# A change to a kernel

A Trainium2 kernel in raw Bass. Each change is traced through the code before it is run; then its result is given, and at the end why.

## The inputs

From the reference program:

~~~python
kernel_name = 'mk_conv_attn_hybrid_d4_conv_nchw256_r4_ad93f4'
~~~

The reference program's inputs, by name, type and shape:

~~~text
x: float32 [8, 64, 16, 16]
L0_conv_w_qkv: float32 [192, 64, 1, 1]
L0_conv_w_dw: float32 [192, 1, 5, 5]
L0_conv_w_pw: float32 [192, 8, 1, 1]
L0_conv_w_proj: float32 [64, 128, 1, 1]
L0_conv_bn_gamma: float32 [64]
L0_conv_bn_beta: float32 [64]
L0_conv_bn_mean: float32 [64]
L0_conv_bn_var: float32 [64]
L1_conv_weight: float32 [64, 64, 3, 3]
L2_attn_Wcq: float32 [64, 24]
L2_attn_q_norm_w: float32 [24]
L2_attn_Wq_nope: float32 [24, 512]
L2_attn_Wq_rope: float32 [24, 256]
L2_attn_Wckv: float32 [64, 32]
L2_attn_kv_norm_w: float32 [32]
L2_attn_Wk_nope: float32 [32, 512]
L2_attn_Wv: float32 [32, 512]
L2_attn_Wk_rope: float32 [64, 16]
L2_attn_W_imp: float32 [64, 1]
L2_attn_Wsel_k: float32 [64, 768]
L2_attn_Wsel_v: float32 [64, 512]
L2_attn_Wwin_k: float32 [64, 768]
L2_attn_Wwin_v: float32 [64, 512]
L2_attn_Wgate: float32 [64, 3]
L2_attn_Wproj: float32 [512, 64]
L2_ffn_router_w: float32 [8, 64]
L2_ffn_w1: float32 [8, 64, 64]
L2_ffn_b1: float32 [8, 64]
L2_ffn_w2: float32 [8, 64, 64]
L2_ffn_b2: float32 [8, 64]
L3_attn_w_qkv: float32 [64, 384]
L3_attn_w_out: float32 [128, 64]
L3_attn_b_out: float32 [64]
L3_ffn_Wr: float32 [64, 8]
L3_ffn_br: float32 [8]
L3_ffn_W1: float32 [8, 64, 128]
L3_ffn_b1: float32 [8, 128]
L3_ffn_W2: float32 [8, 128, 64]
L3_ffn_b2: float32 [8, 64]
L3_ffn_gamma: float32 [64]
L3_ffn_beta: float32 [64]
~~~

## The kernel

This version passes the check below. Parts that the changes do not touch are left out, as marked.

~~~python
from contextlib import ExitStack
import numpy as np
import concourse.bass as bass
from concourse import mybir
ALU = mybir.AluOpType
ACT = mybir.ActivationFunctionType
AX = mybir.AxisListType
F32 = mybir.dt.float32
BF16 = mybir.dt.bfloat16
P = 128
B, C, H, W = 8, 64, 16, 16
T = H * W
NT = T // P
PITCH = 20
HEADS, NOPE, ROPE, VDIM = 16, 32, 16, 32
CQ, CKV = 24, 32
HD = NOPE + ROPE
KEEP, WINDOW = 128, 32
NEG = -1.0e9
E, DE = 8, 64
# ... lines 21 to 42 left out
    at, out = 0, {}
# ... lines 44 to 47 left out
def build(nc, x_in, prep_in, early_in, late_in, masks_in, final_in, y_out):
    ctx = ExitStack()
    with ctx:
        def sb(name, shape, dt=F32):
            return ctx.enter_context(nc.sbuf_tensor(name, shape, dt))
        sems = {}
        def S(name):
            if name not in sems:
                sems[name] = ctx.enter_context(nc.semaphore("s_" + name))
            return sems[name]
# ... lines 58 to 61 left out
        late = sb("late", [P, ln])
# ... lines 63 to 66 left out
        kwT = sb("kwT", [P, HEADS, T])
        prep = pr[:, 1, :, :].rearrange("p a n -> p (a n)")[:, 0:pn]
        masks32 = kwT[:, :, :].rearrange("p h t -> p (h t)")[:, 0:mn]
        final = kwT[:, :, :].rearrange("p h t -> p (h t)")[:, 0:fn]
        def cst(name):
            for table, tile in ((eo, early), (lo, late), (mo, masks), (po, prep), (fo, final)):
                if name in table:
                    a, n = table[name]
                    return tile[:, a:a + n]
        ident, identb = cst("ident"), cst("identb")
# ... lines 77 to 81 left out
        f1 = cst("f1").rearrange("p (e m) -> p e m", e=E)
        f2 = cst("f2").rearrange("p (e m) -> p e m", e=E)
# ... lines 84 to 95 left out
        half = sb("half", [P, 1])
# ... lines 97 to 104 stand in the diff
        mv2 = sb("mv2", [P, 2, 2])
        gv2 = sb("gv2", [P, 2])
        mv = sb("mv", [P, 2, 2])
# ... lines 108 to 121 stand in the diff
        xnT = sb("xnT", [P, T])
# ... lines 123 to 126 left out
        cn = sb("cn", [P, NT, 64])
        cnT = sb("cnT", [P, T])
        gl = sb("gl", [P, BR])
        gs = sb("gs", [P, 8])
        gate = sb("gate", [P, BR])
        all_gates = sb("all_gates", [P, B, BR])
        k1n = sb("k1n", [P, T])
        k1h = sb("k1h", [P, T])
        cnH = sb("cnH", [P, T])
        xnH = sb("xnH", [P, T])
        selH = sb("selH", [P, KEEP])
        xp = sb("xp", [P, NT, C])
        xpT = sb("xpT", [P, T])
# ... lines 140 to 145 left out
        selT = sb("selT", [P, KEEP])
        k1T = sb("k1T", [P, T])
        qT = sb("qT", [P, HEADS, T])
        ksT = sb("ksT", [P, HEADS, KEEP])
        k1b = sb("k1b", [P, T], BF16)
        qb = sb("qb", [P, 2, 2, T], BF16)
        kwb = sb("kwb", [P, 2, 2, T], BF16)
        ksb = sb("ksb", [P, 2, 2, KEEP], BF16)
        v1 = sb("v1", [P, NT, HEADS * VDIM])
        vw = sb("vw", [P, NT, HEADS * VDIM])
        vs = sb("vs", [P, HEADS * VDIM])
        mx = sb("mx", [P, NT, HB])
        mh = sb("mh", [P, NT, P], BF16)
# ... lines 159 to 167 left out
        c8 = sb("c8", [P, NT, 8])
# ... lines 169 to 183 left out
        x4 = sb("x4", [P, NT, C])
        x4T = sb("x4T", [P, T])
        all_t4 = sb("all_t4", [P, B, NT, C])
        all_x4 = sb("all_x4", [P, B, NT, C])
        xbar = sb("xbar", [P, B])
        lr = sb("lr", [P, E])
        rw = sb("rw", [P, E])
        rt = sb("rt", [P, 12])
        load = sb("load", [P, E])
        r8 = sb("r8", [P, E, E])
        r8b = sb("r8b", [P, E, E])
# ... lines 195 to 207 stand in the diff
        PV = bank("pv")
        heads = [bank("heads0"), bank("heads1")]
        SA, SB_, SC = bank("side_a"), bank("side_b"), bank("side_c")
        def window(i, dy, dx):
            return img[i][:, dy:dy + H, dx:dx + W]
        PAIRS = HEADS // 2
        PAIR_UNITS = 7
        VALUES = [("v1", 0), ("v1", 1), ("vw", 0), ("vw", 1), ("vs", 0)]
        UNITS = PAIR_UNITS * PAIRS + len(VALUES) + 1
        MAX_OUT = {"max0": (0, HEADS, 2, P), "max1": (HB, HEADS, 1, T), "max2": (2 * HEADS, 2 * HEADS, 2, P),
                   "max3": (HB + 2 * HEADS, HEADS, 1, BAND)}
        MAX_PARTS = {"max0": [(0, 0, 0, 0, P), (0, 1, 2 * P, 0, P)], "max1": [(1, 0, 0, 0, T)],
# ... lines 220 to 234 stand in the diff
                value = (kind, k) in VALUES
                unit_plan.append((r_, HEAD_UNITS + unit_at if value else unit_at - len(VALUES), kind, k))
                unit_at += 1
        unit_plan = [[u[1:] for u in unit_plan if u[0] == r_] for r_ in range(ROUNDS)]
        assert unit_at == UNITS
        def starts(image, n):
            return n >= 0 or type(image) is not int or image > 0
        block = ctx.enter_context(nc.Block())
        def run(eng, step):
# ... lines 244 to 248 left out
            step(None, B - 1, B - 2, B - 3)
            step(None, None, B - 1, B - 2)
            step(None, None, None, B - 1)
# ... lines 252 to 275 stand in the diff
            sp.dma_start(early[:, :], early_in).then_inc(S("early"), 16)
            sp.dma_start(late[:, :], late_in).then_inc(S("late"), 16)
            sp.dma_start(masks32, masks_in).then_inc(S("masks"), 16)
            with sp.Fori(0, B) as b:
                sp.wait_ge(S("x_free"), b + 1)
                for half_ in range(2):
# ... lines 282 to 291 stand in the diff
            pool.wait_ge(S("half"), 1)
# ... lines 293 to 313 left out
            def back(n, image):
                yield from idle(4)
                for t in range(NT):
                    pool.wait_ge(S("y_biased"), image * NT + t + 1)
                    nc.gpsimd.tensor_tensor(yb[:, t, :, :], yb[:, t, :, :],
                                            comb[:, t, :].unsqueeze(2).broadcast_to((P, E, C)), ALU.mult)\
                        .then_inc(S("y_weighted"), 1)
                yield
# ... lines 322 to 328 stand in the diff
                def side():
                    if fresh is not None:
                        yield from front(fresh + 1)
                    elif prev is not None:
                        yield from idle(OUT_ROUND + 1)
                    if prev is not None:
                        yield from back(prev + 1, prev)
                def add_branches(of, g):
                    pool.wait_ge(S("branch_out"), of * 12 + 3 * g + 3)
                    if g == 0 and starts(of, -1):
                        pool.wait_ge(S("attn_out"), of)
                    nc.gpsimd.tensor_tensor(oT[:, g, :], ob[:, g % 2, 0, :], ob[:, g % 2, 1, :], ALU.add)\
                        .then_inc(S("pool_add"), 1)
                    pool.wait_ge(S("pool_add"), of * 4 + g + 1)
# ... lines 343 to 356 stand in the diff
        @block.tensor
        def _(pe):
            wide = [ring[0], ring[1], heads[0], heads[1]]
# ... lines 360 to 371 left out
            pe.wait_ge(S("late"), 16)
# ... lines 373 to 483 left out
            def back(n, image):
# ... lines 485 to 513 left out
                pe.matmul(SA[:, 0:T], cst("q3"), xpT[:, :], start=True, stop=True)
                for t in range(NT):
# ... lines 516 to 522 stand in the diff
                    m = pe.matmul(SA[:, 0:P], kvf[:, t, P:2 * P], kvf[:, t, 0:P], start=(t == 0),
# ... lines 524 to 539 left out
                m.then_inc(S("token_mean"), 1)
                yield
            def step(fresh, nxt, image, prev):
                def side():
                    if fresh is not None:
                        yield from front(fresh + 1)
                    elif prev is not None:
                        yield from idle(OUT_ROUND + 1)
                    if prev is not None:
                        yield from back(prev + 1, prev)
                def units(of, u, kind, k):
                    dst = heads[u % 2]
# ... lines 552 to 558 stand in the diff
                                          start=True, stop=True)
                    elif kind == "kw":
# ... lines 561 to 567 left out
                    elif kind == "turn":
                        after(of + 1, "mh_ready")
                        pe.sem_inc(S("pe_gap"), 1)
# ... lines 571 to 573 left out
                    elif kind[0] == "v":
                        src = {"v1": cnH, "vw": xnH, "vs": selH}[kind]
                        m = pe.matmul(dst[:, :], src[:, k * P:(k + 1) * P], cst("w_v1" if kind == "v1" else "w_v"),
# ... lines 577 to 589 stand in the diff
                                                  start=False, stop=True)
                                elif br == 2:
                                    m = pe.matmul(out, identb, cst("band_s" if qt == 0 else "band_s1"),
                                                  start=False, stop=True)
                    m.then_inc(S("unit_full"), 1)
                def fold(out, br, h, q_, nq, stop):
                    r = br * HEADS + h
                    return pe.matmul(out, pick[:, r:r + 1].broadcast_to((P, P)), mT[:, q_:q_ + nq],
                                     start=False, stop=stop)
# ... lines 599 to 604 stand in the diff
                    if t >= 2 or starts(image, -1):
# ... lines 606 to 666 left out
                def main(r):
                    if r < SCORE_UNITS:
                        scores(r)
# ... lines 670 to 716 stand in the diff
                for name in names:
                    act.wait_ge(S(name), n)
            def front(n, image):
# ... lines 720 to 727 left out
                act.activation(vtok[:, :, C:P], kv_tok(SA, C), ACT.Copy).then_inc(S("kv_ready"), 1)
# ... lines 729 to 732 left out
                act.activation(xnT[0:C, :], SA[0:C, 0:T], ACT.Copy).then_inc(S("xnT1"), 1)
# ... lines 734 to 755 left out
            def back(n, image):
                yield
                after(n, "xn2_turned")
                act.activation(xpT[0:C, :], SB_[0:C, 0:T], ACT.Copy).then_inc(S("xnT2"), 1)
                yield
                after(n, "logit_max")
                for t in range(NT):
                    act.activation(pe8[:, t, :], SA[:, t * E:(t + 1) * E], ACT.Exp, bias=c8[:, t, 1:2],
                                   accum_out=c8[:, t, 2:3]).then_inc(S("logit_exp"), 1)
                yield
                for u in range(2):
                    act.wait_ge(S("hidden"), image * 2 + u + 1)
                    for i in range(2):
                        a = act.activation(hm[:, 2 * u + i, :], (SC, SB_)[u][:, i * T:(i + 1) * T], ACT.Gelu,
                                           bias=cst("b1")[:, 2 * u + i:2 * u + i + 1])
                a.then_inc(S("gelu1"), 1)
                yield from idle(4)
                after(n, "xn3_turned")
                act.activation(xpT[0:C, :], SB_[0:C, 0:T], ACT.Copy).then_inc(S("xnT3"), 1)
# ... lines 775 to 781 stand in the diff
                act.wait_ge(S("xbar_kept"), n)
                act.sem_inc(S("sc_free"), 1)
                yield
            def step(fresh, nxt, image, prev):
                def side():
                    if fresh is not None:
                        yield from front(fresh + 1, fresh)
                    elif prev is not None:
                        yield from idle(OUT_ROUND + 1)
                    if prev is not None:
                        yield from back(prev + 1, prev)
                def units(of, u, kind, k):
# ... lines 794 to 805 stand in the diff
                        act.wait_ge(S("unit_free"), of * UNITS + u)
                        if kind == "turn":
                            if image is not None:
                                act.wait_ge(S("scores"), image * SCORE_UNITS + SCORE_UNITS)
                            act.activation(mT[:, :], heads[u % 2][:, 0:P].bitcast(BF16), ACT.Copy)\
# ... lines 811 to 816 stand in the diff
                            dst = {"v1": v1[:, k, :], "vw": vw[:, k, :], "vs": vs[:, :]}[kind]
                            act.activation(dst, heads[u % 2][:, :], ACT.Copy).then_inc(S("unit_free"), 1)
                def main(r):
                    if r == 0:
                        act.wait_ge(S("handed"), image * 5 + 5)
                        if starts(image, -1):
                            act.wait_ge(S("scores"), image * SCORE_UNITS)
                        act.activation(k1T[:, :], k1h[:, :], ACT.Copy).then_inc(S("k1T_taken"), 1)
                    if r < SCORE_UNITS:
                        hp, i = r // 4, r % 4
                        g = hp // 2
                        if hp % 2 == 0 and i == 0 and (g >= 2 or starts(image, -1)):
                            act.wait_ge(S("weighed"), image * 12 + 3 * (g - 1))
                        w = 2 * BAND if i == 3 else 512
# ... lines 831 to 863 stand in the diff
            count = [0]
            def link(ins):
                count[0] += 1
                ins.then_inc(S("dve_chain"), 1)
                dve.wait_ge(S("dve_chain"), count[0])
# ... lines 869 to 875 stand in the diff
            link(V.memset(vtok[:, :, P:P + 1], 1.0))
            dve.sem_inc(S("x_free"), 1)
            dve.wait_ge(S("prep"), 16)
            dve.wait_ge(S("early"), 16)
            V.tensor_tensor(scaled[:, :, :], cst("wi_kv").unsqueeze(1).broadcast_to((P, 26, C)),
                            dw_kv.unsqueeze(2).broadcast_to((P, 26, C)), ALU.mult).then_inc(S("scaled"), 1)
# ... lines 882 to 888 left out
            V.tensor_scalar(bnc[:, 0:1], bn[:, 3:4], 1e-5, None, ALU.add).then_inc(S("bn_var"), 1)
# ... lines 890 to 909 left out
            def tok(src):
                return src[:, 0:NT * C].rearrange("p (t c) -> p t c", t=NT)
# ... lines 912 to 936 left out
            def layer_stats(t, st_, mv_, which):
                for i in range(NT):
                    a = V.bn_stats(st_[:, i, :], t[:, i, :])
                link(a)
                for i in range(NT):
                    a = V.bn_aggr(mv_[:, i, :], st_[:, i, :])
                link(a)
                V.tensor_scalar(mv_[:, :, 1], mv_[:, :, 1], 1e-5, None, ALU.add).then_inc(S(f"ln{which}_var"), 1)
            def layer_apply(n, t, mv_, gv_, out, which):
                after(n, f"ln{which}_rstd")
                for i in range(NT):
                    a = V.tensor_scalar(out[:, i, :], t[:, i, :], mv_[:, i, 0:1], gv_[:, i:i + 1],
                                        ALU.subtract, ALU.mult)
                if which < 5:
                    a.then_inc(S(f"xn{which}"), 1)
                else:
                    link(a)
            def front(n, image):
                dve.wait_ge(S("x_loaded"), image * 32 + 32)
                group_stats(xin, 1)
# ... lines 957 to 962 stand in the diff
# ... lines 963 to 965 left out
                V.tensor_copy(kv1[:, :], SA[:, 0:T]).then_inc(S("kv1_copied"), 1)
# ... lines 967 to 976 left out
                V.tensor_tensor(o0[:, :], SA[:, 0:T], rec0[:, :], ALU.mult).then_inc(S("o0_ready"), 1)
# ... lines 978 to 1044 left out
                V.tensor_copy(k1n[32:64, :], cnT[32:64, :]).then_inc(S("k1n"), 1)
# ... lines 1046 to 1058 left out
            def back(n, image):
# ... lines 1060 to 1111 left out
                link(V.tensor_tensor(kq, k3, k3, ALU.mult))
# ... lines 1113 to 1119 stand in the diff
                V.tensor_tensor(kq, k3, bc(2), ALU.mult).then_inc(S("kv3_normed"), 1)
# ... lines 1121 to 1137 left out
            def step(fresh, nxt, image, prev):
                restart()
                def side():
                    if fresh is not None:
                        yield from front(fresh + 1, fresh)
                    elif prev is not None:
                        yield from idle(OUT_ROUND + 1)
                    if prev is not None:
                        yield from back(prev + 1, prev)
                def units(of, u, kind, k):
                    mx_flat = mx[:, :, :].rearrange("p t c -> p (t c)")
# ... lines 1149 to 1158 stand in the diff
                        dve.sem_inc(S("heads_ready"), 1)
                    elif kind in MAX_PARTS:
                        dve.wait_ge(S("unit_full"), of * UNITS + u + 1)
                        first, apart, parts, keys = MAX_OUT[kind]
                        a = V.tensor_reduce(mx_flat[:, first:first + parts * apart]
                                            .rearrange("p (a b) -> p a b", a=parts)[:, :, 2 * k:2 * k + 2],
# ... lines 1165 to 1171 stand in the diff
                                                   in1=mh[:, :, 0:HB], op0=ALU.mult, op1=ALU.subtract)\
                                .then_inc(S("mh_ready"), 1)
                def branch(of, u):
                    g, br = u // 3, u % 3
                    dve.wait_ge(S("weighed"), of * 12 + u + 1)
                    if br == 0 and (g >= 2 or starts(of, -1)):
                        dve.wait_ge(S("o_summed"), of * 4 + g - 1)
                    link(V.reciprocal(rden[:, :], PV[:, T:2 * T]))
                    V.scalar_tensor_tensor(out=ob[:, g % 2, br, :], in0=PV[:, 0:T], scalar=gate[:, br:br + 1],
# ... lines 1181 to 1188 stand in the diff
                    if r == OUT_ROUND:
                        if starts(image, -1):
                            dve.wait_ge(S("branch_out"), image * 12)
# ... lines 1192 to 1204 stand in the diff
            link(V.tensor_reduce(rt[R, 0:1], lr[R, :], AX.X, ALU.max))
            V.tensor_scalar(rt[R, 1:2], rt[R, 0:1], -1.0, None, ALU.mult).then_inc(S("route_max"), 1)
            dve.wait_ge(S("route_exp"), 1)
            link(V.reciprocal(rt[R, 3:4], rt[R, 2:3]))
            V.tensor_scalar(rw[R, :], rw[R, :], rt[R, 3:4], None, ALU.mult).then_inc(S("route1"), 1)
            dve.wait_ge(S("route_load"), 1)
# ... lines 1211 to 1217 left out
            V.tensor_scalar(rt[R, 5:6], rt[R, 4:5], -1.0, None, ALU.mult).then_inc(S("route_max"), 1)
            dve.wait_ge(S("route_exp"), 2)
# ... lines 1220 to 1230 left out
            V.tensor_scalar(rt[R, 9:10], rt[R, 8:9], -1.0, None, ALU.mult).then_inc(S("route_max"), 1)
            dve.wait_ge(S("route_exp"), 3)
            link(V.tensor_tensor(rw[R, :], rw[R, :], load[R, :], ALU.mult))
            link(V.tensor_reduce(rt[R, 10:11], rw[R, :], AX.X, ALU.add))
            link(V.reciprocal(rt[R, 11:12], rt[R, 10:11]))
            link(V.tensor_scalar(rw[R, :], rw[R, :], rt[R, 11:12], float(T), ALU.mult, ALU.mult))
# ... lines 1237 to 1263 stand in the diff
    k = {}
    k["ident"] = (i == j).astype(f)
# ... lines 1266 to 1270 left out
    key = np.arange(T)[None, :]
# ... lines 1272 to 1295 left out
    at = 0
# ... lines 1297 to 1307 left out
    order = np.arange(192).reshape(8, 3, 8).transpose(1, 0, 2).reshape(192)
# ... lines 1309 to 1384 left out
def kernel(**inputs):
# ... lines 1386 to 1390 left out
    args = [nc.dram_tensor("in_" + k, v.shape, mybir.dt.from_np(v.dtype), kind="ExternalInput").ap()
            for k, v in arrays.items()]
    args.append(nc.dram_tensor("y", (B, C, T), F32, kind="ExternalOutput").ap())
# ... lines 1394 to 1396 left out
~~~

## The check

Each version is built for the chip and then run in the instruction-level simulator with its race detector on. The run must end, and the outputs must be finite and agree with the reference within bounds. A version can fail by a data race, a semaphore race, a deadlock, NaN or inf, wrong values, a read of memory that it has not written, or a refusal by the build. The simulator fills memory that was never written with NaN and refuses most reads of bytes that still belong to an earlier tile.

## Change 1, to the kernel above

~~~diff
--- before.py
+++ after.py
@@ -97,8 +97,9 @@
         onesk = sb("onesk", [P, 32])
         meank = sb("meank", [P, P])
         xin = sb("xin", [P, T])
-        xs = sb("xs", [P, T])
-        xg = sb("xg", [P, T])
+        keep5 = sb("keep5", [P, 5, T])
+        xs, xg, kv1, q0, o0 = [keep5[:, i, :] for i in range(5)]
+        kept = [keep5[:, 0:2, :], keep5[:, 2:4, :], keep5[:, 4, :].rearrange("p (h t) -> p h t", h=2)]
         img = [sb(f"img{i}", [P, PITCH, PITCH]) for i in range(2)]
         st = sb("st", [P, 2, 6])
         st2 = sb("st2", [P, 2, 6])
@@ -108,14 +109,11 @@
         gm = sb("gm", [P, 2])
         gv = sb("gv", [P, 2])
         gt = sb("gt", [P, 2])
-        kv1 = sb("kv1", [P, T])
-        q0 = sb("q0", [P, T])
         ktok = sb("ktok", [P, NT, P])
         vtok = sb("vtok", [P, NT, P + 1])
         kvm = sb("kvm", [P, P])
         ksm = sb("ksm", [P, P])
         den0, rec0 = xg, kv1
-        o0 = sb("o0", [P, T])
         x1 = sb("x1", [P, T])
         t1n = sb("t1n", [P, NT, C])
         xn = sb("xn", [P, NT, C])
@@ -195,13 +193,14 @@
         wd = sb("wd", [P, B, E])
         wdiag = sb("wdiag", [P, B, E])
         ksf = ksT[:, :, :].rearrange("p h t -> p (h t)")
-        x4c = ksf[:, 0:T]
-        w2s = ksf[:, T:T + E * C].rearrange("p (e c) -> p e c", e=E)
-        fb2s = sb("fb2s", [P, C])
-        hf = qT[:, 0:E, :]
+        x4c = [ksf[:, i * T:(i + 1) * T] for i in range(2)]
+        w2s = [ksf[:, 2 * T + i * E * C:2 * T + (i + 1) * E * C].rearrange("p (e c) -> p e c", e=E) for i in range(2)]
+        fb2s = [sb(f"fb2s{i}", [P, C]) for i in range(2)]
+        hf = [qT[:, i * E:(i + 1) * E, :] for i in range(2)]
+        x4s = [x4, xp]
         obf = ob[:, :, :, :].rearrange("p g r t -> p (g r t)")
-        yf, yo, tf = [obf[:, i * NT * C:(i + 1) * NT * C].rearrange("p (t c) -> p t c", t=NT) for i in range(3)]
-        yc = obf[0:C, 3 * NT * C:3 * NT * C + T]
+        yf, yo, *tf = [obf[:, i * NT * C:(i + 1) * NT * C].rearrange("p (t c) -> p t c", t=NT) for i in range(4)]
+        yc = [obf[0:C, 4 * NT * C + i * T:4 * NT * C + (i + 1) * T] for i in range(2)]
         def bank(name):
             return ctx.enter_context(nc.psum_tensor(name, [P, 512], F32))
         ring = [bank("ring0"), bank("ring1")]
@@ -220,15 +219,26 @@
                      "max2": [(0, 2, 0, 0, P), (1, 1, 2 * P, 0, P)], "max3": [(1, 2, 0, T - BAND, BAND)]}
         SCORE_UNITS = 4 * PAIRS
         WEIGH_AT = {8 * g + 8 + d: 3 * g + i for g in range(4) for i, d in enumerate((1, 4, 7))}
-        LATE_ROUND, OUT_ROUND = 2, 4
+        OUT_ROUND = 4
         ROUNDS = 37
+        SIDE_STAGES = (1, 1, 1, 1, 1, 1, 1, 1, 1, 1, 1, 1, 1, 1, 1, 1, 1, 1, 1, 1, 1, 1, 1, 1, 1, 1, 1, 1, 1, 1, 0, 0, 1, 1, 1, 1, 1)
+        PE_ORDER, DVE_ORDER, ACT_ORDER, POOL_ORDER = 'aus', 'aus', 'aus', 'as'
         HEAD_UNITS = UNITS - len(VALUES)
-        at_round = {r: [VALUES[v] for v in vs_] for r, vs_ in enumerate(((0,), (1,), (4,), (2, 3)))}
-        for k in range(PAIRS):
-            for d, kinds in enumerate((("q", "kw"), ("ks",), (), ("max0", "max1"), ("max2", "max3"))):
-                r_ = 4 * k + 4 + d if k < PAIRS - 1 else (32, 33, 33, 34, 35)[d]
-                at_round.setdefault(r_, []).extend((kind, k) for kind in kinds)
-        at_round[36] = [("turn", 0)]
+        at_round = {}
+        for r_, value in zip((0, 1, 3, 3, 2), VALUES):
+            at_round.setdefault(r_, []).append(value)
+        HEADS_AT = (4, 8, 12, 16, 20, 24, 28, 26)
+        HEADS_AFTER = dict(q=0, kw=0, ks=0, max0=2, max1=2, max2=3, max3=3)
+        KEPT = PAIRS - 1
+        PAIR_ORDER = sorted(range(PAIRS), key=lambda k: HEADS_AT[k])
+        slot = {k: i % 2 for i, k in enumerate(PAIR_ORDER)}
+        for k in PAIR_ORDER:
+            for kind, d in HEADS_AFTER.items():
+                at_round.setdefault(HEADS_AT[k] + d, []).append((kind, k))
+        at_round.setdefault(33, []).append(("turn", 0))
+        in_order = [u for r_ in sorted(at_round) for u in at_round[r_] if u[0] in ("q", "kw", "ks")]
+        made = {u: i + 1 for i, u in enumerate(in_order)}
+        FIRST_UNIT = in_order[0]
         unit_plan, unit_at = [], 0
         for r_ in range(ROUNDS):
             for kind, k in at_round.get(r_, []):
@@ -252,24 +262,33 @@
         def idle(n):
             for _ in range(n):
                 yield
-        def rounds(main, late, units, nxt, image, prev, side, units_first=()):
-            def attention(r):
-                if late and prev is not None:
-                    late(r)
-                if main and image is not None:
-                    main(r)
+        def rounds(order, main, late, units, nxt, image, prev, side):
             for r in range(ROUNDS):
-                if r not in units_first:
-                    attention(r)
-                for u, kind, k in unit_plan[r]:
-                    of = image if kind in ("v1", "vw", "vs") else nxt
-                    if units and of is not None:
-                        units(of, u, kind, k)
-                if r in units_first:
-                    attention(r)
-                next(side, None)
+                for part in order:
+                    if part == "a" and late and prev is not None:
+                        late(r)
+                    if part == "a" and main and image is not None:
+                        main(r)
+                    if part == "u" and units:
+                        for u, kind, k in unit_plan[r]:
+                            of = image if kind in ("v1", "vw", "vs") else nxt
+                            if of is not None:
+                                units(of, u, kind, k)
+                    if part == "s":
+                        for _ in range(SIDE_STAGES[r]):
+                            next(side, None)
             for _ in side:
                 pass
+        def second_loop(eng, turn):
+            for b in (-1, 0, 1):
+                turn(b, b % 2)
+            with eng.Fori(1, B // 2 - 1) as i:
+                for parity in range(2):
+                    turn(eng.snap(2 * i + parity), parity)
+            for b in (B - 2, B - 1, B, B + 1):
+                turn(b, b % 2)
+        def there(image):
+            return type(image) is not int or 0 <= image < B
         @block.sync
         def _(sp):
             sp.dma_start(prep, prep_in).then_inc(S("prep"), 16)
@@ -282,10 +301,12 @@
                     sp.dma_start(xin[half_ * C:(half_ + 1) * C, :], x_in[b]).then_inc(S("x_loaded"), 16)
             sp.wait_ge(S("attention_done"), 1)
             sp.dma_start(final, final_in).then_inc(S("final"), 16)
-            with sp.Fori(0, B) as b:
-                sp.wait_ge(S("y_copied"), b + 1)
-                sp.dma_start(y_out[b], yc[:, :]).then_inc(S("y_stored"), 16)
-            sp.wait_ge(S("y_stored"), 16 * (B + 1))
+            with sp.Fori(0, B // 2) as i:
+                for parity in range(2):
+                    sp.wait_ge(S("y_copied"), 2 * i + parity + 1)
+                    sp.dma_start(y_out[2 * i + parity], yc[parity]).then_inc(S(f"y_stored{parity}"), 16)
+            for parity in range(2):
+                sp.wait_ge(S(f"y_stored{parity}"), 16 * (B // 2))
         @block.gpsimd
         def _(pool):
             nc.gpsimd.memset(half[:, :], -0.5).then_inc(S("half"), 1)
@@ -322,7 +343,7 @@
                 rsqrt(n, gv2[:, :], mv2[:, :, 1], "ln3_var", "ln3_rstd")
                 yield from idle(3)
                 rsqrt(n, n3[:, 2, :], n3[:, 1, :], "n3_var", "n3_rstd")
-                yield from idle(6)
+                yield from idle(4)
                 rsqrt(n, gv2[:, :], mv2[:, :, 1], "ln4_var", "ln4_rstd")
                 yield
             def step(fresh, nxt, image, prev):
@@ -343,14 +364,14 @@
                     nc.gpsimd.tensor_tensor(oT[:, g, :], oT[:, g, :], ob[:, g % 2, 2, :], ALU.add)\
                         .then_inc(S("o_summed"), 1)
                 def late(r):
-                    if r == LATE_ROUND:
+                    if WEIGH_AT.get(r + ROUNDS) == 11:
                         add_branches(prev, 3)
                     if r == OUT_ROUND:
                         back_first(prev + 1)
                 def main(r):
                     if WEIGH_AT.get(r, 0) % 3 == 2:
                         add_branches(image, WEIGH_AT[r] // 3)
-                rounds(main, late, None, nxt, image, prev, side())
+                rounds(POOL_ORDER, main, late, None, nxt, image, prev, side())
             run(pool, step)
             with pool.Fori(0, B) as b:
                 rsqrt(b + 1, gv[:, :], mv[:, :, 1], "ln5_var", "ln5_rstd")
@@ -516,7 +537,7 @@
                     m = pe.matmul(SB_[:, t * T:(t + 1) * T], xpT[:, t * P:(t + 1) * P], cst("kv3"),
                                   start=True, stop=True)
                 m.then_inc(S("qkv3"), 1)
-                yield from idle(4)
+                yield from idle(2)
                 after(n, "kv3_normed", "q3_copied")
                 kvf = kvq[:, :, :, :].rearrange("p t g d -> p t (g d)")
                 for t in range(NT):
@@ -552,7 +573,7 @@
                     if u >= 2 or starts(of, -1):
                         pe.wait_ge(S("unit_free"), of * UNITS + u - 1)
                     if kind == "q":
-                        if k == 0:
+                        if (kind, k) == FIRST_UNIT:
                             pe.wait_ge(S("handed"), of * 5 + 5)
                         for i in range(2):
                             m = pe.matmul(dst[:, i * T:(i + 1) * T], w_q[:, 2 * k + i, :], cnH[:, :],
@@ -577,13 +598,13 @@
                                       start=True, stop=True)
                     else:
                         if kind == "max0":
-                            pe.wait_ge(S("heads_bf16"), of * 3 * PAIRS + 3 * k + 3)
+                            pe.wait_ge(S("heads_bf16"), of * 3 * PAIRS + max(made[kind_, k] for kind_ in ("q", "kw", "ks")))
                         for qt, br, at, key0, keys in MAX_PARTS[kind]:
                             for i in range(2):
                                 out = dst[:, at + i * keys:at + (i + 1) * keys]
-                                rhs = (k1b[:, key0:key0 + keys], ksb[:, k % 2, i, :],
-                                       kwb[:, k % 2, i, key0:key0 + keys])[br]
-                                m = pe.matmul(out, qb[:, k % 2, i, qt * P:(qt + 1) * P], rhs,
+                                rhs = (k1b[:, key0:key0 + keys], ksb[:, slot[k], i, :],
+                                       kwb[:, slot[k], i, key0:key0 + keys])[br]
+                                m = pe.matmul(out, qb[:, slot[k], i, qt * P:(qt + 1) * P], rhs,
                                               start=True, stop=(br == 1))
                                 if br == 0:
                                     m = pe.matmul(out[:, keys - P:keys], identb, cst("causal_s"),
@@ -599,6 +620,8 @@
                 def scores(t):
                     hp, i = t // 4, t % 4
                     h0 = 2 * hp
+                    if hp == KEPT and i == 0:
+                        pe.wait_ge(S("moved"), image * 3 + 3)
                     dst = ring[t % 2]
                     if t == 0:
                         after(image + 1, "mT", "k1T_taken")
@@ -670,47 +693,68 @@
                     if r in WEIGH_AT:
                         weigh(image, WEIGH_AT[r])
                 def late(r):
-                    if r == LATE_ROUND:
-                        weigh(prev, 11)
+                    if r + ROUNDS in WEIGH_AT:
+                        weigh(prev, WEIGH_AT[r + ROUNDS])
                     if r == OUT_ROUND:
                         back_first(prev + 1, prev)
-                rounds(main, late, units, nxt, image, prev, side(), units_first=(0,))
+                rounds(PE_ORDER, main, late, units, nxt, image, prev, side())
             run(pe, step)
-            pe.wait_ge(S("final"), 16)
-            pe.wait_ge(S("xbar_kept"), B)
-            pe.matmul(SB_[0:B, 0:E], xbar[:, :], cst("r3"), start=True, stop=True).then_inc(S("route_logits"), 1)
-            pe.wait_ge(S("route1"), 1)
-            pe.matmul(SB_[0:B, 16:16 + E], meank[0:B, 0:B], rw[0:B, :], start=True, stop=True)\
-                .then_inc(S("route_load"), 1)
-            pe.wait_ge(S("route2"), 1)
-            pe.matmul(SA[:, 0:B * E], meank[:, :], wdiag[:, :, :].rearrange("p b e -> p (b e)"),
-                      start=True, stop=True).then_inc(S("route_bc"), 1)
-            with pe.Fori(0, B) as b:
-                n = pe.snap(b + 1)
-                pe.wait_ge(S("x4_fetched"), n)
+            def turn_in(b, parity):
+                pe.wait_ge(S("x4_fetched"), b + 1)
                 pe.sem_inc(S("pe_gap"), 1)
                 for t in range(NT):
-                    m = pe.transpose(SA[0:C, T + t * P:T + (t + 1) * P], x4[:, t, :], ident)
+                    m = pe.transpose(SA[0:C, t * P:(t + 1) * P], x4s[parity][:, t, :], ident)
                 m.then_inc(S("x4_turned"), 1)
-                pe.wait_ge(S("x4c"), n)
-                pe.wait_ge(S("f_in"), n)
+            def hidden(b, parity):
+                pe.wait_ge(S("x4c"), b + 1)
                 for e in range(E):
-                    m = pe.matmul(wide[e // 2][:, (e % 2) * T:(e % 2 + 1) * T], f1[:, e, :], x4c[:, :],
+                    if e % 2 == 0 and (type(b) is not int or b > 0):
+                        pe.wait_ge(S("f_gelu"), b * E - E + e + 2)
+                    m = pe.matmul(wide[e // 2][:, (e % 2) * T:(e % 2 + 1) * T], f1[:, e, :], x4c[parity][:, :],
                                   start=True, stop=True)
                     if e % 2:
                         m.then_inc(S("f_hidden"), 1)
+            def experts(b, parity):
+                pe.wait_ge(S("f_in"), b + 1)
                 pe.wait_ge(S("f_gelu"), b * E + E)
+                if type(b) is not int or b > 0:
+                    pe.wait_ge(S("f_read"), b)
                 for t in range(NT):
                     for e in range(E):
-                        m = pe.matmul(SB_[:, t * C:(t + 1) * C], hf[:, e, t * P:(t + 1) * P], w2s[:, e, :],
-                                      start=(e == 0), stop=False)
-                    m = pe.matmul(SB_[:, t * C:(t + 1) * C], meank[:, :], fb2s[:, :], start=False, stop=True)
+                        m = pe.matmul(SB_[:, t * C:(t + 1) * C], hf[parity][:, e, t * P:(t + 1) * P],
+                                      w2s[parity][:, e, :], start=(e == 0), stop=False)
+                    m = pe.matmul(SB_[:, t * C:(t + 1) * C], meank[:, :], fb2s[parity][:, :], start=False, stop=True)
                 m.then_inc(S("f_out"), 1)
-                pe.wait_ge(S("tf_ready"), n)
+            def turn_out(b, parity):
+                pe.wait_ge(S("tf_ready"), b + 1)
+                if type(b) is not int or b > 0:
+                    pe.wait_ge(S("y_copied"), b)
                 pe.sem_inc(S("pe_gap"), 1)
                 for t in range(NT):
-                    m = pe.transpose(SA[0:C, t * P:(t + 1) * P], tf[:, t, :], ident)
+                    m = pe.transpose(SC[0:C, t * P:(t + 1) * P], tf[parity][:, t, :], ident)
                 m.then_inc(S("f_turned"), 1)
+            def route():
+                pe.wait_ge(S("xbar_kept"), B)
+                pe.matmul(SB_[0:B, 0:E], xbar[:, :], cst("r3"), start=True, stop=True).then_inc(S("route_logits"), 1)
+                pe.wait_ge(S("route1"), 1)
+                pe.matmul(SB_[0:B, 16:16 + E], meank[0:B, 0:B], rw[0:B, :], start=True, stop=True)\
+                    .then_inc(S("route_load"), 1)
+                pe.wait_ge(S("route2"), 1)
+                pe.matmul(PV[:, 0:B * E], meank[:, :], wdiag[:, :, :].rearrange("p b e -> p (b e)"),
+                          start=True, stop=True).then_inc(S("route_bc"), 1)
+            def turn(b, parity):
+                if there(b):
+                    hidden(b, parity)
+                if type(b) is int and b == 0:
+                    route()
+                if there(b - 1 if type(b) is int else b):
+                    experts(b - 1, 1 - parity)
+                if there(b + 1 if type(b) is int else b):
+                    turn_in(b + 1, 1 - parity)
+                if there(b - 2 if type(b) is int else b):
+                    turn_out(b - 2, parity)
+            pe.wait_ge(S("final"), 16)
+            second_loop(pe, turn)
         @block.scalar
         def _(act):
             def after(n, *names):
@@ -775,7 +819,7 @@
                 yield
                 after(n, "qkv3")
                 act.activation(q3[:, :], SA[:, 0:T], ACT.Copy).then_inc(S("q3_copied"), 1)
-                yield from idle(8)
+                yield from idle(6)
                 after(n, "token_mean")
                 slot = slice(image, image + 1) if type(image) is int else bass.ds(image, 1)
                 act.activation(xbar[0:C, slot], SC[0:C, 0:1], ACT.Copy).then_inc(S("xbar_kept"), 1)
@@ -794,12 +838,13 @@
                     if kind in ("q", "kw", "ks"):
                         i = ("q", "kw", "ks").index(kind)
                         src, dst = ((qT, qb), (kwT, kwb), (ksT, ksb))[i]
-                        if kind == "q" and k == 0:
+                        if (kind, k) == FIRST_UNIT:
                             hand_over(of)
-                        act.wait_ge(S("heads_ready"), of * 3 * PAIRS + 3 * k + i + 1)
-                        if k >= 2:
-                            act.wait_ge(S("unit_full"), of * UNITS + last_max[k - 2] + 1)
-                        act.activation(dst[:, k % 2, :, :], src[:, 2 * k:2 * k + 2, :], ACT.Copy)\
+                        act.wait_ge(S("heads_ready"), of * 3 * PAIRS + made[kind, k])
+                        if k in last_max:
+                            act.wait_ge(S("unit_full"), of * UNITS + last_max[k] + 1)
+                        act.activation(dst[:, slot[k], :, :], kept[i] if k == KEPT else src[:, 2 * k:2 * k + 2, :],
+                                       ACT.Copy)\
                             .then_inc(S("heads_bf16"), 1)
                     elif kind == "turn" or kind[0] == "v":
                         act.wait_ge(S("unit_full"), of * UNITS + u + 1)
@@ -811,6 +856,9 @@
                                 .then_inc(S("unit_free"), 1)
                             act.wait_ge(S("unit_free"), of * UNITS + u + 1)
                             act.sem_inc(S("mT"), 1)
+                            for src_, dst in zip(kept, (qT, kwT, ksT)):
+                                act.activation(dst[:, 2 * KEPT:2 * KEPT + 2, :], src_, ACT.Copy)\
+                                    .then_inc(S("moved"), 1)
                         else:
                             if starts(of, -1):
                                 act.wait_ge(S("weighed"), of * 12 - {"v1": 2, "vs": 1, "vw": 0}[kind])
@@ -831,33 +879,39 @@
                         act.wait_ge(S("scores"), image * SCORE_UNITS + r + 1)
                         act.activation(pr[:, g % 2, hp % 2, 512 * i:512 * i + w], ring[r % 2][:, 0:w], ACT.Exp,
                                        scale=SCALE).then_inc(S("exp_done"), 1)
-                rounds(main, None, units, nxt, image, prev, side())
-            last_max = {k: u for units in unit_plan for u, kind, k in units if kind == "max3"}
+                rounds(ACT_ORDER, main, None, units, nxt, image, prev, side())
+            max3 = {k: u for units in unit_plan for u, kind, k in units if kind == "max3"}
+            last_max = {PAIR_ORDER[i]: max3[PAIR_ORDER[i - 2]] for i in range(2, PAIRS)}
             act.sem_inc(S("sc_free"), 1)
             run(act, step)
+            wide = [ring[0], ring[1], heads[0], heads[1]]
+            def route():
+                for k, (src, dst, sums) in enumerate(((lr, rw, rt[0:B, 2:3]), (rw, lr, rt[0:B, 6:7]), (lr, rw, None))):
+                    act.wait_ge(S("route_max"), k + 1)
+                    act.activation(dst[0:B, :], src[0:B, :], ACT.Exp, bias=rt[0:B, 4 * k + 1:4 * k + 2],
+                                   **({} if sums is None else {"accum_out": sums})).then_inc(S("route_exp"), 1)
+            def turn(b, parity):
+                if there(b):
+                    if type(b) is not int or b >= 2:
+                        act.wait_ge(S("f_out"), b - 1)
+                    for e in range(E):
+                        if e % 2 == 0:
+                            act.wait_ge(S("f_hidden"), b * 4 + e // 2 + 1)
+                        act.activation(hf[parity][:, e, :], wide[e // 2][:, (e % 2) * T:(e % 2 + 1) * T], ACT.Gelu,
+                                       bias=cst("fb1")[:, e:e + 1]).then_inc(S("f_gelu"), 1)
+                if there(b + 1 if type(b) is int else b):
+                    act.wait_ge(S("x4_turned"), b + 2)
+                    act.activation(x4c[1 - parity][0:C, :], SA[0:C, 0:T], ACT.Copy).then_inc(S("x4c"), 1)
+                if type(b) is int and b == -1:
+                    route()
+                if there(b - 2 if type(b) is int else b):
+                    act.wait_ge(S("f_turned"), b - 1)
+                    if type(b) is not int or b >= 4:
+                        stored = 16 * (b // 2 - 1) if type(b) is int else act.snap((b - parity) * 8 - 16)
+                        act.wait_ge(S(f"y_stored{parity}"), stored)
+                    act.activation(yc[parity], SC[0:C, 0:T], ACT.Copy).then_inc(S("y_copied"), 1)
             act.wait_ge(S("final"), 16)
-            act.wait_ge(S("route_max"), 1)
-            act.activation(rw[0:B, :], lr[0:B, :], ACT.Exp, bias=rt[0:B, 1:2], accum_out=rt[0:B, 2:3])\
-                .then_inc(S("route_exp"), 1)
-            act.wait_ge(S("route_max"), 2)
-            act.activation(lr[0:B, :], rw[0:B, :], ACT.Exp, bias=rt[0:B, 5:6], accum_out=rt[0:B, 6:7])\
-                .then_inc(S("route_exp"), 1)
-            act.wait_ge(S("route_max"), 3)
-            act.activation(rw[0:B, :], lr[0:B, :], ACT.Exp, bias=rt[0:B, 9:10]).then_inc(S("route_exp"), 1)
-            wide = [ring[0], ring[1], heads[0], heads[1]]
-            act.sem_inc(S("y_stored"), 16)
-            with act.Fori(0, B) as b:
-                n = act.snap(b + 1)
-                act.wait_ge(S("x4_turned"), n)
-                act.activation(x4c[0:C, :], SA[0:C, T:2 * T], ACT.Copy).then_inc(S("x4c"), 1)
-                for e in range(E):
-                    if e % 2 == 0:
-                        act.wait_ge(S("f_hidden"), b * 4 + e // 2 + 1)
-                    act.activation(hf[:, e, :], wide[e // 2][:, (e % 2) * T:(e % 2 + 1) * T], ACT.Gelu,
-                                   bias=cst("fb1")[:, e:e + 1]).then_inc(S("f_gelu"), 1)
-                act.wait_ge(S("f_turned"), n)
-                act.wait_ge(S("y_stored"), b * 16 + 16)
-                act.activation(yc[:, :], SA[0:C, 0:T], ACT.Copy).then_inc(S("y_copied"), 1)
+            second_loop(act, turn)
         @block.vector
         def _(dve):
             V = nc.vector
@@ -869,7 +923,7 @@
             def restart():
                 count[0] = 0
                 dve.sem_clear(S("dve_chain"))
-            for tile in (img[0], img[1], xnT, xpT, cnT, selT, cnH, xnH, selH, cn, k1n, xbar, mh, wdiag, fb2s, gs):
+            for tile in (img[0], img[1], xnT, xpT, cnT, selT, cnH, xnH, selH, cn, k1n, xbar, mh, wdiag, fb2s[0], fb2s[1], gs):
                 V.memset(tile[:], 0.0)
             V.memset(onesk[:, :], 1.0)
             V.memset(meank[:, :], 1.0 / T)
@@ -957,6 +1011,8 @@
                 yield
                 group_var(n, SB_, 1)
                 yield
+                if type(image) is not int or image >= 2:
+                    dve.wait_ge(S("moved"), image * 3 - 3)
                 group_apply(n, xin, 1)
                 V.tensor_scalar(xs[:, :], xin[:, :], bnc[:, 3:4], None, ALU.add).then_inc(S("x_free"), 1)
                 yield
@@ -1113,7 +1169,7 @@
                 link(V.tensor_reduce(n3[:, 1, :], kq, AX.X, ALU.add))
                 V.tensor_scalar(n3[:, 1, :], n3[:, 1, :], 1.0 / 16, 1e-5, ALU.mult, ALU.add)\
                     .then_inc(S("n3_var"), 1)
-                yield from idle(3)
+                yield
                 link(V.tensor_tensor(t3[:, :, :], t3[:, :, :], cst("bout").unsqueeze(1).broadcast_to((P, NT, C)),
                                      ALU.add))
                 after(n, "n3_rstd")
@@ -1149,10 +1205,14 @@
                     src = heads[u % 2]
                     if kind in ("q", "kw", "ks"):
                         dve.wait_ge(S("unit_full"), of * UNITS + u + 1)
-                        if kind == "q" and image is not None:
+                        if kind == "q" and k == KEPT:
+                            if starts(of, -1):
+                                dve.wait_ge(S("moved"), of * 3)
+                        elif kind == "q" and image is not None:
                             dve.wait_ge(S("scores"), image * SCORE_UNITS + 4 * k + 4)
                         dst, tab, w_ = {"q": (qT, "qtab", T), "kw": (kwT, "ktab", T), "ks": (ksT, "ktab", P)}[kind]
-                        link(V.tensor_tensor(dst[:, 2 * k:2 * k + 2, :],
+                        at = kept[("q", "kw", "ks").index(kind)] if k == KEPT else dst[:, 2 * k:2 * k + 2, :]
+                        link(V.tensor_tensor(at,
                                              src[:, 0:2 * w_].rearrange("p (h t) -> p h t", h=2),
                                              cst(tab)[:, 0:w_].unsqueeze(1).broadcast_to((P, 2, w_)), ALU.mult))
                         dve.sem_inc(S("unit_free"), 1)
@@ -1165,7 +1225,7 @@
                                             src[:, 0:2 * parts * keys].rearrange("p (a h t) -> p a h t", h=2, t=keys),
                                             AX.X, ALU.max)
                         a.then_inc(S("unit_free"), 1)
-                        if kind == "max3" and k == PAIRS - 1:
+                        if kind == "max3" and k == PAIR_ORDER[-1]:
                             dve.wait_ge(S("unit_free"), of * UNITS + u + 1)
                             link(V.tensor_scalar(mh[:, :, 0:HB], mx[:, :, :], -1.0, None, ALU.mult))
                             V.scalar_tensor_tensor(out=mh[:, :, HB:2 * HB], in0=mx[:, :, :], scalar=-1.0,
@@ -1181,8 +1241,8 @@
                                            in1=rden[:, :], op0=ALU.mult, op1=ALU.mult)\
                         .then_inc(S("branch_out"), 1)
                 def late(r):
-                    if r == LATE_ROUND:
-                        branch(prev, 11)
+                    if r + ROUNDS in WEIGH_AT:
+                        branch(prev, WEIGH_AT[r + ROUNDS])
                     if r == OUT_ROUND:
                         back_first(prev + 1, prev)
                 def main(r):
@@ -1192,13 +1252,51 @@
                         link(V.tensor_copy(gate[:, :], all_gates[:, image, :]))
                     if r in WEIGH_AT:
                         branch(image, WEIGH_AT[r])
-                rounds(main, late, units, nxt, image, prev, side(), units_first=range(ROUNDS))
+                rounds(DVE_ORDER, main, late, units, nxt, image, prev, side())
                 if image is not None and nxt is None:
                     dve.sem_inc(S("attention_done"), 1)
             run(dve, step)
+            def fetch(b, parity):
+                if type(b) is not int or b >= 2:
+                    dve.wait_ge(S("x4_turned"), b - 1)
+                V.tensor_copy(x4s[parity][:, :, :], all_x4[:, b, :, :]).then_inc(S("x4_fetched"), 1)
+            def scale_weights(b, parity):
+                link(V.tensor_copy(c8[:, 0, :], wd[:, b, :]))
+                V.tensor_tensor(w2s[parity][:, :, :], f2, c8[:, 0, :].unsqueeze(2).broadcast_to((P, E, C)), ALU.mult)
+                link(V.tensor_tensor(c8[0:E, 1, :], c8[0:E, 0, :], ident[0:E, 0:E], ALU.mult))
+                link(V.tensor_reduce(rt[0:E, 0:1], c8[0:E, 1, :], AX.X, ALU.add))
+                link(V.tensor_scalar(fb2s[parity][0:E, :], cst("fb2")[0:E, :], rt[0:E, 0:1], float(T),
+                                     ALU.mult, ALU.mult))
+                dve.sem_inc(S("f_in"), 1)
+            def finish(b, parity):
+                dve.wait_ge(S("f_out"), b + 1)
+                link(V.tensor_tensor(yf[:, :, :], tok(SB_), all_x4[:, b, :, :], ALU.add))
+                dve.sem_inc(S("f_read"), 1)
+                layer_stats(yf, st, mv, 5)
+                layer_apply(b + 1, yf, mv, gv, yo, 5)
+                link(V.tensor_tensor(yo[:, :, :], yo[:, :, :], cst("gamma").unsqueeze(1).broadcast_to((P, NT, C)),
+                                     ALU.mult))
+                link(V.tensor_tensor(yo[:, :, :], yo[:, :, :], cst("beta").unsqueeze(1).broadcast_to((P, NT, C)),
+                                     ALU.add))
+                if type(b) is not int or b >= 2:
+                    dve.wait_ge(S("f_turned"), b - 1)
+                V.tensor_tensor(tf[parity][:, :, :], yo[:, :, :], all_t4[:, b, :, :], ALU.add)\
+                    .then_inc(S("tf_ready"), 1)
+            def turn(b, parity):
+                if type(b) is not int or b >= 0:
+                    restart()
+                if there(b - 1 if type(b) is int else b):
+                    finish(b - 1, 1 - parity)
+                if type(b) is not int or 0 <= b and b + 2 < B:
+                    fetch(b + 2, parity)
+                if type(b) is not int or 0 <= b + 1 < B:
+                    scale_weights(b + 1, 1 - parity)
             dve.wait_ge(S("final"), 16)
             restart()
-            V.memset(x4c, 0.0)
+            for parity in range(2):
+                V.memset(x4c[parity], 0.0)
+            dve.wait_ge(S("token_mean"), B)
+            fetch(0, 0)
             R = slice(0, B)
             dve.wait_ge(S("route_logits"), 1)
             link(V.tensor_tensor(lr[R, :], SB_[R, 0:E], cst("br3")[R, :], ALU.add))
@@ -1237,27 +1335,9 @@
             V.tensor_tensor(wdiag[R], rw[R, :].unsqueeze(1).broadcast_to((B, B, E)),
                             ident[R, 0:B].unsqueeze(2).broadcast_to((B, B, E)), ALU.mult).then_inc(S("route2"), 1)
             dve.wait_ge(S("route_bc"), 1)
-            link(V.tensor_copy(wd[:, :, :], SA[:, 0:B * E].rearrange("p (b e) -> p b e", b=B)))
-            with dve.Fori(0, B) as b:
-                restart()
-                n = dve.snap(b + 1)
-                V.tensor_copy(x4[:, :, :], all_x4[:, b, :, :]).then_inc(S("x4_fetched"), 1)
-                link(V.tensor_copy(c8[:, 0, :], wd[:, b, :]))
-                V.tensor_tensor(w2s[:, :, :], f2, c8[:, 0, :].unsqueeze(2).broadcast_to((P, E, C)), ALU.mult)
-                link(V.tensor_tensor(c8[0:E, 1, :], c8[0:E, 0, :], ident[0:E, 0:E], ALU.mult))
-                link(V.tensor_reduce(rt[0:E, 0:1], c8[0:E, 1, :], AX.X, ALU.add))
-                link(V.tensor_scalar(fb2s[0:E, :], cst("fb2")[0:E, :], rt[0:E, 0:1], float(T), ALU.mult, ALU.mult))
-                dve.sem_inc(S("f_in"), 1)
-                dve.wait_ge(S("f_out"), n)
-                link(V.tensor_tensor(yf[:, :, :], tok(SB_), all_x4[:, b, :, :], ALU.add))
-                layer_stats(yf, st, mv, 5)
-                layer_apply(n, yf, mv, gv, yo, 5)
-                link(V.tensor_tensor(yo[:, :, :], yo[:, :, :], cst("gamma").unsqueeze(1).broadcast_to((P, NT, C)),
-                                     ALU.mult))
-                link(V.tensor_tensor(yo[:, :, :], yo[:, :, :], cst("beta").unsqueeze(1).broadcast_to((P, NT, C)),
-                                     ALU.add))
-                V.tensor_tensor(tf[:, :, :], yo[:, :, :], all_t4[:, b, :, :], ALU.add).then_inc(S("tf_ready"), 1)
-                dve.wait_ge(S("y_copied"), n)
+            link(V.tensor_copy(wd[:, :, :], PV[:, 0:B * E].rearrange("p (b e) -> p b e", b=B)))
+            fetch(1, 1)
+            second_loop(dve, turn)
 def _shape_constants():
     f = np.float32
     i, j = np.arange(P)[:, None], np.arange(P)[None, :]
~~~

### Trace

1. Hunks in order.
 - `keep5` replaces xs, xg, kv1, q0, o0; `kept` gives three views of it.
 - x4c, w2s, fb2s, hf, tf and yc become pairs; `x4s = [x4, xp]`.
 - The schedule tables are new: `HEADS_AT`, `slot`, `made`, `KEPT`, `SIDE_STAGES`, and the part orders.
 - `rounds` is rewritten; `second_loop` and `there` are added.
 - SP stores by parity on `y_stored0` and `y_stored1`.
 - Idle counts in `back` shrink on Pool, PE, ACT and DVE.
 - `late` is driven by `r + ROUNDS in WEIGH_AT`.
 - The `moved` semaphore is added.
 - The expert phase is pipelined on PE, ACT and DVE, with `f_read` added.

2. Unit order. The values land in rounds 0, 1, 3, 3, 2, giving v1_0, v1_1, vs, vw_0, vw_1. All precede round 4, where heads start, so `HEAD_UNITS + unit_at` and `unit_at - len(VALUES)` hold. `PAIR_ORDER` is 0..5, 7, 6. Pair 7 has q/kw/ks at 26, max0/max1 at 28 and max2/max3 at 29; pair 6 has 28, 30, 31; turn is at 33. The count is 5 + 56 + 1 = 62 = UNITS.

3. Could a bf16 slot be overwritten early? `slot` gives pair 7 slot 0 and pair 6 slot 1. `last_max[7]` is max3 of pair 4 (round 23), and `last_max[6]` is max3 of pair 5 (round 27). `unit_full` at those counts means PE has read the slot. `made` gives pair 7 the numbers 19–21 and pair 6 22–24, matching DVE and ACT order, so max0 waits for 21 and 24. `max3` with `k == PAIR_ORDER[-1]` is pair 6, the last reduction before mh is built.

4. Does DVE overwrite live scores operands? For k < 7 it waits `scores >= image*32 + 4k + 4`. Pair 6 at round 28 needs 28 scores, issued by PE in rounds 0..27. Pair 0 at round 4 needs four. Both are reachable.

5. Pair 7 goes into `kept` and ACT copies it at turn. Does that copy hit qT[14:16] while PE still reads it? ACT first waits `scores >= image*32 + 32`; scores(31) is issued in round 31, turn in 33. PE opens pair 7 with `pe.wait_ge(S("moved"), image * 3 + 3)`, and three activations per image increment it: for image 0 that is 3, for image 7 that is 24, equal to the total. Only ACT raises `moved`.

6. `kept` against the front. With fresh = i, the previous step turned nxt = i-2, so `moved` is 3(i-1) = 3i-3, which is the wait before xs is written for `image >= 2`. Images 0 and 1 precede any pair 7 write. The opposite direction: DVE writes `kept` at round 26 in the step whose front ran from round 0. Most front and back stages are left out; no printed line uses these buffers after the front. The DVE wait `moved >= of*3` covers the prior ACT copies. Shapes: kept[2] is [P,2,128], matching ks.

7. Do the part orders deadlock? Every engine now runs a, u, s per round, Pool a, s. At round 2 PE runs `weigh(prev, 11)` since 39-37 = 2, DVE runs branch 11 and Pool adds group 3. vw at round 3 waits `weighed >= 12*of`, already issued at round 2; vs at round 2 needs 12*of-1, from round 36. v1 needs unit 9, round 33. Every printed dependency points backwards.

8. Are the shortened idles aligned? On ACT the q3 copy is back stage 8 and token_mean was 16, now 14. On Pool the n3 rsqrt is at stage 8 and ln4 moves from 14 to 12. PE's wait moves from +4 to +2 after qkv3, DVE's from +3 to +1 after n3_var. All later stages move by two. `SIDE_STAGES` skips rounds 30 and 31 on every engine alike. DVE's own stage number is partly hidden; the printed counts are consistent.

9. Aliases in the final phase. ob holds 1536 floats per partition; yf, yo, tf take 512 and yc ends at 1024. ksf holds 2048; x4c takes 512, w2s ends at 1536. hf uses both halves of qT. `attention_done` follows branch 10, which waits on a weigh issued after all scores, so loading `final` into kwT is safe; the pending weigh 11 reads no kwT on the printed lines.

10. First trips. DVE waits `token_mean >= B` before fetch(0) overwrites x4. PE turn -1 transposes image 0 into SA. ACT copies x4c[0], then enters route. PE turn 0 issues hidden(0) with no gelu wait, then route; its logits go to SB_, its broadcast to PV. Does route block on ACT? ACT is already inside its route, and DVE waits for logits before its loop. The exp operands are lr→rw, rw→lr, lr→rw with biases 1, 5, 9, as removed. Then fetch(1,1) allows turn_in(1).

11. Middle trip b = 4. hidden(4) waits `f_gelu >= 32-8+e+2`, so both gelus of a bank are finished before rewriting. experts(3) waits f_in 4, f_gelu 32, f_read 3: SB_ has been read by finish(2). turn_in(5) waits x4_fetched 6; SA's previous content was copied, since hidden(4) needed x4c 5. turn_out(2) waits tf_ready 3 and y_copied 2, protecting SC. ACT waits f_out 3 before hf[0], i.e. experts(2) is done.

12. Could DVE rewrite a pair member early? At b = 4 finish(3) waits f_out 4, then fetch(6) waits x4_turned 5, then scale_weights(5) rewrites w2s[1], last read by experts(3). finish(3) waits f_turned 2 before tf[1], last read by turn_out(1). x4c[1] is rewritten after all of f_hidden for image 4, beyond hidden(3).

13. Does the chain clear race? `restart` follows a `link` wait at the end of scale_weights or a finish whose links were waited. Turn -1 does not clear and count continues.

14. Stores. At b = 4, ACT waits `16*(2-1) = 16` on parity 0: image 0 stored. In the loop `(b-parity)*8-16` gives 0, 0, 16, 16 for b = 2..5; at 9 it is 48. One DMA per parity semaphore is in flight, since ACT withholds the next yc until the last is stored; the Trainium skill's DMA page warns against sharing a semaphore between DMAs in flight, and this avoids it. SP ends at 64 each.

15. Last trips. b = 6 fetches nothing and scales 7; b = 8 runs experts(7), finish(7), turn_out(6); b = 9 turns out 7. `there` closes the rest. Fori(1, 3) covers 2..5 exactly.

16. Operands: PSUM is touched only by PE, ACT and DVE, and each new DVE operation reads at most one PSUM tensor, as the Trainium skill's PSUM page requires. Added space is one [P, 64] tile.

17. Forecast: no printed line shows a fault. The riskiest access is pair 7 in `kept`, closed by the three `moved` waits; the remaining doubt is hidden front and back stages. A pass is expected.

Verdict before the run: it passes the check (chance of passing: 80 in 100).

### Result

The version passed the check.

## Why change 1 passed

A near version deadlocked:

~~~text
DeadlockException: Deadlock detected!
simulate(): machine quiescent with 53 timeline(s) still parked — deadlock:
  core 0 I-124: parked on SemWait { wait: SyncWait { sync_type: semaphore, id: 114, ant_name: Some("s_gn1_var"), wait_mode: sem_ge_imm, wait_value: Some(3), wait_reg: None }, receive_overhead_ns: 35 }
  core 0 I-4498: parked on SemWait { wait: SyncWait { sync_type: semaphore, id: 231, ant_name: Some("s_heads_ready"), wait_mode: sem_ge_imm, wait_value: Some(22), wait_reg: None }, receive_overhead_ns: 4 }
[cut]
~~~

From that version to this one:

~~~diff
--- before.py
+++ after.py
@@ -237,4 +237,7 @@
                 at_round.setdefault(HEADS_AT[k] + d, []).append((kind, k))
         at_round.setdefault(33, []).append(("turn", 0))
+        in_order = [u for r_ in sorted(at_round) for u in at_round[r_] if u[0] in ("q", "kw", "ks")]
+        made = {u: i + 1 for i, u in enumerate(in_order)}
+        FIRST_UNIT = in_order[0]
         unit_plan, unit_at = [], 0
         for r_ in range(ROUNDS):
@@ -571,5 +574,5 @@
                         pe.wait_ge(S("unit_free"), of * UNITS + u - 1)
                     if kind == "q":
-                        if k == 0:
+                        if (kind, k) == FIRST_UNIT:
                             pe.wait_ge(S("handed"), of * 5 + 5)
                         for i in range(2):
@@ -596,5 +599,5 @@
                     else:
                         if kind == "max0":
-                            pe.wait_ge(S("heads_bf16"), of * 3 * PAIRS + 3 * k + 3)
+                            pe.wait_ge(S("heads_bf16"), of * 3 * PAIRS + max(made[kind_, k] for kind_ in ("q", "kw", "ks")))
                         for qt, br, at, key0, keys in MAX_PARTS[kind]:
                             for i in range(2):
@@ -836,7 +839,7 @@
                         i = ("q", "kw", "ks").index(kind)
                         src, dst = ((qT, qb), (kwT, kwb), (ksT, ksb))[i]
-                        if kind == "q" and k == 0:
+                        if (kind, k) == FIRST_UNIT:
                             hand_over(of)
-                        act.wait_ge(S("heads_ready"), of * 3 * PAIRS + 3 * k + i + 1)
+                        act.wait_ge(S("heads_ready"), of * 3 * PAIRS + made[kind, k])
                         if k in last_max:
                             act.wait_ge(S("unit_full"), of * UNITS + last_max[k] + 1)
~~~

Heads are now built out of index order. `HEADS_AT` ends in 28, 26, so pair 7 is built in round 26 and pair 6 in round 28. `heads_ready` and `heads_bf16` only count completions, so a wait must use a head's place in build order. `made` supplies it: 19–21 for pair 7, 22–24 for pair 6. This rule comes from the code.

The near version kept `3 * k + i + 1`. For image 0, pair 7's `q` then waits for 22, the value in the message, but DVE reaches only 21 before pair 6's `q`. In round 28 pair 7's `max0` precedes pair 6's units in the plan, and PE holds it until `heads_bf16` reaches `3*7+3 = 24`, while ACT has made 18. So PE never issues pair 6's `q`, DVE never raises the 22nd count, and ACT stays parked. The PE and DVE waits are read from the code, since the message is cut. The `s_gn1_var` wait for 3 is likely Pool already in the next step's front.

Here ACT waits `made[kind, k]` and PE the maximum of the pair's three, 21 for pair 7. Correcting only one of the two waits would still leave a cycle (not run). Before the reorder, index order equalled build order, which made the old formula right.

On a chip. No chip run of this version is shown, and a pass in the simulator leaves that open.

The trace in hindsight. The forecast was right. Step 3 decided it: it recounted 19–21 and 22–24 and matched them to the `max0` waits of 21 and 24. It did not say that the index formula would close a cycle, and step 17 ranked pair 7's access to `kept` as riskiest instead.



Steps 6 and 8 leaned on left-out front and back stages, and step 17 said so. The passing run settles that doubt for the simulator only. The recounted values hold: 62 units, round 2 for weigh 11, store waits 0, 0, 16, 16 for b = 2 to 5, and 48 at b = 9.

To carry over. When a schedule change reorders work that is tracked by a counting semaphore, check that every wait derived from the item's index now uses its place in the new order, on each engine that waits.
